# A change to a kernel

A Trainium2 kernel in Tile for eight cores. Each change is traced through the code before it is run; then its result is given, and at the end why.

## The inputs

From the reference program:

~~~python
kernel_name = 'mk_seq_postln_d1_jaxref_r8_f2b1ae'
~~~

The reference program's inputs, by name, type and shape, before any split over the cores:

~~~text
L0_attn_hidden_states: bfloat16 [2, 512, 512]
L0_attn_w_in: bfloat16 [1284, 512]
L0_attn_conv_w: bfloat16 [768, 4]
L0_attn_conv_b: bfloat16 [768]
L0_attn_A_log: bfloat16 [4]
L0_attn_D: bfloat16 [4]
L0_attn_dt_bias: bfloat16 [4]
L0_attn_w_out: bfloat16 [512, 512]
L0_attn_ln1_w: bfloat16 [512]
L0_attn_ln2_w: bfloat16 [512]
L0_attn_gate_w: bfloat16 [1792, 512]
L0_attn_up_w: bfloat16 [1792, 512]
L0_attn_down_w: bfloat16 [512, 1792]
L0_ffn_w_gate: bfloat16 [1376, 512]
L0_ffn_w_up: bfloat16 [1376, 512]
L0_ffn_w_down: bfloat16 [512, 1376]
~~~

## The kernel

This version passes the check below.

~~~python
import contextlib
import concourse.bass as bass
from concourse import mybir
ALL = ("core_a", "core_b", "hbm")
BF = mybir.dt.bfloat16
F32 = mybir.dt.float32
ACTF = mybir.ActivationFunctionType
OP = mybir.AluOpType
EPS = 1e-5
def input_shard_spec():
    return {
        "L0_attn_hidden_states": ("core_a", None, None),
        "L0_attn_A_log": (("core_b", "hbm"),),
        "L0_attn_D": (("core_b", "hbm"),),
        "L0_attn_dt_bias": (("core_b", "hbm"),),
        "L0_attn_w_out": (ALL, None),
        "L0_attn_gate_w": (ALL, None),
        "L0_attn_up_w": (ALL, None),
        "L0_attn_down_w": (ALL, None),
        "L0_ffn_w_gate": (ALL, None),
        "L0_ffn_w_up": (ALL, None),
        "L0_ffn_w_down": (ALL, None),
    }
def kernel(tc, ins, outs):
    with contextlib.ExitStack() as es:
        _body(es, tc, ins, outs)
def _body(es, tc, ins, outs):
    nc = tc.nc
    V, S, G, PE, SP = nc.vector, nc.scalar, nc.gpsimd, nc.tensor, nc.sync
    es.enter_context(nc.allow_non_contiguous_dma(reason="small parameter vectors"))
    pool = es.enter_context(tc.sbuf_pool(name="sb", bufs=1))
    psT = es.enter_context(tc.psum_pool(name="psT", bufs=2))
    psM = es.enter_context(tc.psum_pool(name="psM", bufs=6))
    es.enter_context(tc.manual_schedule())
    shared = dict(w_nat="q", fq="q", x_scaled="i", inter="i", gu_nat="s", sil="s", x_nat="g", gs="g", Am="a", fg="a", dg="f", finter="f", xo2="v", v2="v")
    def sb(shape, dtype, name):
        return pool.tile(shape, dtype, name=name, tag=shared.get(name, name))
    def trp():
        return psT.tile([128, 1024], BF, name="T", tag="T")
    def mmp():
        return psM.tile([128, 512], F32, name="mm", tag="mm")
    hid = ins["L0_attn_hidden_states"]
    w_in = ins["L0_attn_w_in"]
    wo_d = sb([128, 8, 256], BF, "wo_d")
    wa_d = sb([128, 8, 896], BF, "wa_d")
    wb_d = sb([128, 8, 896], BF, "wb_d")
    wd2 = sb([128, 8, 14 * 64], BF, "wd2")
    wd3 = sb([128, 8, 16 * 88], BF, "wd3")
    wd4 = sb([128, 8, 11 * 64], BF, "wd4")
    yr = sb([128, 8, 128], BF, "yr")
    fsr = sb([128, 8, 4], F32, "fsr")
    fin = sb([128, 8, 512], BF, "fin")
    xn_ = sb([128, 4, 512], BF, "x_nat")
    xr = hid[0, :, :].rearrange("(c p) d -> p c d", p=128)
    wn = sb([128, 4, 512], BF, "w_nat")
    SP.dma_start(out=xn_[:, 0:2, :], in_=xr[:, 0:2, :])
    S.dma_start(out=xn_[:, 2:4, :], in_=xr[:, 2:4, :])
    SP.dma_start(out=wn[:, 0:2, :], in_=w_in[512:768, :].rearrange("(j p) d -> p j d", p=128))
    h_s = SP.partition_id() % 4
    SP.dma_start(out=wn[:, 2, :], in_=w_in[bass.ds(h_s * 128 + 768, 128), :])
    SP.dma_start(out=wn[:, 3, :], in_=w_in[bass.ds(h_s * 128, 128), :])
    cw = sb([128, 3, 4], BF, "cw")
    cb = sb([128, 3], BF, "cb")
    SP.dma_start(out=cw[:, 0:2, :], in_=ins["L0_attn_conv_w"][0:256, :].rearrange("(j p) t -> p j t", p=128))
    SP.dma_start(out=cw[:, 2, :], in_=ins["L0_attn_conv_w"][bass.ds(h_s * 128 + 256, 128), :])
    gun = sb([112, 4, 512], BF, "gu_nat")
    S.preload_act_table_set("natural_log_exp_and_others")
    S.dma_start(out=gun[:, 0:2, :], in_=ins["L0_attn_gate_w"].rearrange("(j p) d -> p j d", p=112))
    SP.dma_start(out=gun[:, 2:4, :], in_=ins["L0_attn_up_w"].rearrange("(j p) d -> p j d", p=112))
    SP.dma_start(out=cb[:, 0:2], in_=ins["L0_attn_conv_b"][0:256].rearrange("(j p) -> p j", p=128))
    SP.dma_start(out=cb[:, 2:3], in_=ins["L0_attn_conv_b"][bass.ds(h_s * 128 + 256, 128)].unsqueeze(1))
    won = sb([64, 512], BF, "wo_nat")
    SP.dma_start(out=won[:], in_=ins["L0_attn_w_out"][:, :])
    x_own = sb([128, 512], BF, "x_own")
    SP.dma_start(out=x_own[:], in_=hid[0, bass.ds(h_s * 128, 128), :])
    fgn = sb([86, 4, 512], BF, "fg_nat")
    SP.dma_start(out=fgn[:, 0:2, :], in_=ins["L0_ffn_w_gate"].rearrange("(j p) d -> p j d", p=86))
    SP.dma_start(out=fgn[:, 2:4, :], in_=ins["L0_ffn_w_up"].rearrange("(j p) d -> p j d", p=86))
    fdn = sb([64, 1376], BF, "fd_nat")
    SP.dma_start(out=fdn[:], in_=ins["L0_ffn_w_down"][:, :])
    dn = sb([64, 1792], BF, "d_nat")
    SP.dma_start(out=dn[:], in_=ins["L0_attn_down_w"][:, :])
    idt = sb([128, 128], BF, "idt")
    ones = sb([128, 512], BF, "ones")
    V.memset(idt[:], 0.0)
    G.affine_select(out=idt[:], in_=idt[:], compare_op=OP.not_equal, fill=1.0, base=0, pattern=[[-1, 128]], channel_multiplier=1)
    V.memset(ones[:], 1.0)
    neg = sb([128, 128], BF, "neg")
    V.memset(neg[:], 0.0)
    wdt = sb([128, 4], BF, "wdt")
    G.dma_start(out=wdt[:], in_=w_in[bass.ds(G.partition_id() % 4 + 1280, 1), :].rearrange("o (k p) -> p (o k)", p=128))
    ln1 = sb([128, 4], BF, "ln1")
    G.dma_start(out=ln1[:], in_=ins["L0_attn_ln1_w"].rearrange("(k p) -> p k", p=128))
    hp = sb([128, 3], BF, "hp")
    for i, n in enumerate(["L0_attn_A_log", "L0_attn_D", "L0_attn_dt_bias"]):
        G.dma_start(out=hp[:, i : i + 1], in_=ins[n][:].unsqueeze(0).to_broadcast([128, 1]))
    ln2 = sb([128, 4], BF, "ln2")
    G.dma_start(out=ln2[:], in_=ins["L0_attn_ln2_w"].rearrange("(k p) -> p k", p=128))
    trim = sb([128, 512], BF, "trim")
    G.affine_select(out=trim[:], in_=ones[:], compare_op=OP.is_ge, fill=0.0, base=0, pattern=[[1, 512]], channel_multiplier=-1)
    strict = sb([128, 128], BF, "strict")
    G.affine_select(out=strict[:], in_=ones[:, 0:128], compare_op=OP.is_gt, fill=0.0, base=0, pattern=[[-1, 128]], channel_multiplier=1)
    G.affine_select(out=neg[:], in_=neg[:], compare_op=OP.is_ge, fill=-30000.0, base=0, pattern=[[1, 128]], channel_multiplier=-1)
    onef = sb([128, 128], F32, "onef")
    V.memset(onef[:], 1.0)
    ysrc = sb([128, 8, 128], BF, "ysrc")
    V.memset(ysrc[:], 0.0)
    fsum = sb([128, 4], F32, "fsum")
    V.memset(fsum[:], 0.0)
    epsc = sb([128, 1], F32, "epsc")
    V.memset(epsc[:], EPS)
    mhalf = sb([128, 128], F32, "mhalf")
    V.memset(mhalf[:], -0.5)
    pre = sb([128, 3, 515], BF, "pre")
    V.memset(pre[:, :, 0:3], 0.0)
    src3 = sb([128, 16, 88], BF, "src3")
    V.memset(src3[:, 12:16, :], 0.0)
    fdq = sb([64, 11, 8, 16], BF, "fdq")
    V.memset(fdq[:, 10, :, :], 192.0)
    cc = es.enter_context(
        tc.collective(
            replica_groups=[list(range(8))],
            shared_outs=[wo_d[:], wa_d[:], wb_d[:], wd2[:], wd3[:], wd4[:], yr[:], fsr[:], fin[:]],
            sems=9,
        )
    )
    def bcast(dst, src, slot, pat="R p f -> S p R f", **kw):
        mode = kw or dict(repeat=pat)
        inc = cc.remote_dma_broadcast_einops(dst, src, remote_sem=cc.sems[slot], **mode)
        cc.wait_inc(cc.sems[slot], inc, acquire=[dst])
    def flat(t):
        return t[:].rearrange("p m s -> p (m s)")
    def warm(n):
        p = mmp()
        for _ in range(n):
            PE.matmul(p[:], ones[:, 0:128], ones[:], start=True, stop=True)
    warm(6)
    ss1 = sb([128, 4], F32, "ss1")
    rs1 = sb([128, 4], F32, "rs1")
    junk = sb([128, 512], BF, "junk")
    junk2 = sb([128, 512], BF, "junk2")
    xT = sb([128, 4, 512], BF, "xT")
    xs_ = sb([128, 4, 512], BF, "x_scaled")
    wT = sb([128, 4, 4, 128], BF, "wT")
    ln1f = sb([128, 4], F32, "ln1f")
    ln2f = sb([128, 4], F32, "ln2f")
    def wtrans(jj):
        t = trp()
        for j in range(2):
            for k in range(4):
                o = (k * 2 + j) * 128
                PE.transpose(t[:, o : o + 128], wn[:, 2 * jj + j, k * 128 : k * 128 + 128], idt[:])
        return t
    def xtrans(cp):
        t = trp()
        for c in range(2):
            for k in range(4):
                o = (k * 2 + c) * 128
                PE.transpose(t[:, o : o + 128], xs_[:, 2 * cp + c, k * 128 : k * 128 + 128], idt[:])
        return t
    def xstat(cp):
        c = 2 * cp
        S.activation(junk[:], xn_[:, c, :], ACTF.Square, accum_out=ss1[:, c : c + 1])
        V.tensor_tensor_reduce(junk2[:], xn_[:, c + 1, :], xn_[:, c + 1, :], 1.0, 0.0, OP.mult, OP.add, ss1[:, c + 1 : c + 2])
        S.activation(rs1[:, c : c + 2], ss1[:, c : c + 2], ACTF.Ln, bias=epsc[:], scale=1.0 / 512)
        S.activation(rs1[:, c : c + 2], rs1[:, c : c + 2], ACTF.Exp, scale=-0.5)
    def xscale(cp):
        for c in (2 * cp, 2 * cp + 1):
            V.tensor_scalar(xs_[:, c, :], xn_[:, c, :], rs1[:, c : c + 1], None, OP.mult)
    xstat(0)
    xscale(0)
    xstat(1)
    V.tensor_copy(ln1f[:], ln1[:])
    xscale(1)
    t0 = xtrans(0)
    t1 = wtrans(0)
    V.tensor_copy(xT[:, :, 0:256], t0[:].rearrange("p (k r) -> p k r", k=4))
    for k in range(4):
        S.activation(wT[:, k, 0:2, :], t1[:, k * 256 : k * 256 + 256].rearrange("p (j r) -> p j r", j=2), ACTF.Copy, scale=ln1f[:, k : k + 1])
    t2 = xtrans(1)
    V.tensor_copy(xT[:, :, 256:512], t2[:].rearrange("p (k r) -> p k r", k=4))
    t3 = wtrans(1)
    for k in range(4):
        S.activation(wT[:, k, 2:4, :], t3[:, k * 256 : k * 256 + 256].rearrange("p (j r) -> p j r", j=2), ACTF.Copy, scale=ln1f[:, k : k + 1])
    hpf = sb([128, 3], F32, "hpf")
    cwf = sb([128, 3, 4], F32, "cwf")
    cbf = sb([128, 3], F32, "cbf")
    wdl = sb([128, 4], BF, "wdl")
    V.tensor_tensor(wdl[:], wdt[:], ln1[:], OP.mult)
    V.tensor_copy(hpf[:], hp[:])
    V.tensor_copy(cwf[:], cw[:])
    V.tensor_copy(cbf[:], cb[:])
    V.tensor_copy(ln2f[:], ln2[:])
    dg = sb([128, 13, 128], BF, "dg")
    for b in (1, 2, 0):
        for tp in range(4):
            (G if b == 0 else V).tensor_scalar(dg[:, b * 4 + tp, :], idt[:], cwf[:, b, tp : tp + 1], None, OP.mult)
    G.tensor_scalar(dg[:, 12, :], idt[:], hpf[:, 1:2], None, OP.mult)
    eA = sb([128, 1], F32, "eA")
    S.activation(eA[:], hpf[:, 0:1], ACTF.Exp)
    dtp = mmp()
    for c in range(4):
        for k in range(4):
            PE.matmul(dtp[:, c : c + 1], xT[:, k, c * 128 : c * 128 + 128], wdl[:, k : k + 1], start=k == 0, stop=k == 3)
    au = sb([128, 4], F32, "au")
    dt = sb([128, 4], F32, "dt")
    ru = sb([128, 4], F32, "ru")
    S.activation(au[:], dtp[:, 0:4], ACTF.Abs, bias=hpf[:, 2:3])
    V.tensor_scalar(ru[:], dtp[:, 0:4], hpf[:, 2:3], 0.0, OP.add, OP.max)
    S.activation(au[:], au[:], ACTF.Exp, scale=-1.0)
    S.activation(au[:], au[:], ACTF.Ln, bias=1.0)
    V.tensor_tensor(dt[:], au[:], ru[:], OP.add)
    aa = sb([128, 4], F32, "aa")
    V.tensor_scalar(aa[:], dt[:], eA[:], -1.0, OP.mult, OP.mult)
    Am = sb([128, 4, 512], BF, "Am")
    act = sb([128, 3, 512], BF, "act")
    zs = sb([128, 512], BF, "zs")
    def proj(b):
        p = mmp()
        for k in range(4):
            PE.matmul(p[:], wT[:, k, b, :], xT[:, k, :], start=k == 0, stop=k == 3)
        return p
    def gutrans(half):
        t = trp()
        for k in range(4):
            for g in range(2):
                o = (k * 2 + g) * 112
                PE.transpose(t[:, o : o + 112], gun[:, 2 * g + half, k * 128 : k * 128 + 128], idt[0:112, 0:112])
        return t
    def conv(b):
        p = mmp()
        for tp in range(4):
            PE.matmul(p[:], dg[:, b * 4 + tp, :], pre[:, b, tp : tp + 512], start=tp == 0, stop=tp == 3)
        return p
    srcA = sb([128, 16, 56], BF, "srcA")
    srcB = sb([128, 16, 56], BF, "srcB")
    srcO = sb([128, 64, 4], BF, "srcO")
    pb = proj(1)
    V.tensor_copy(pre[:, 1, 3:515], pb[:])
    S.preload_act_table_set("silu_and_others")
    pc = proj(2)
    for c in range(4):
        V.tensor_scalar(Am[:, c, 0 : 512 - 128 * c], trim[:, 0 : 512 - 128 * c], aa[:, c : c + 1], None, OP.mult)
    V.tensor_copy(pre[:, 2, 3:515], pc[:])
    tA = gutrans(0)
    for k in range(4):
        S.activation(
            srcA[:, :, k * 14 : k * 14 + 14].rearrange("p m s -> p s m"),
            tA[:, k * 224 : k * 224 + 224].rearrange("p (s m) -> p s m", m=16),
            ACTF.Copy,
            scale=ln2f[:, k : k + 1],
        )
    bcast(wa_d[:], flat(srcA), 0)
    px = proj(0)
    V.tensor_copy(pre[:, 0, 3:515], px[:])
    tO = trp()
    for k in range(4):
        PE.transpose(tO[:, k * 64 : k * 64 + 64], won[:, k * 128 : k * 128 + 128], idt[0:64, 0:64])
    S.copy(srcO[:].rearrange("p c h -> p h c"), tO[:, 0:256].rearrange("p (h c) -> p h c", h=4))
    V.tensor_reduce(fsum[0:86, 0:1], fgn[:, 0:2, :], mybir.AxisListType.XY, OP.add, apply_absolute_value=True)
    V.tensor_reduce(fsum[0:86, 1:2], fgn[:, 2:4, :], mybir.AxisListType.XY, OP.add, apply_absolute_value=True)
    V.tensor_reduce(fsum[0:64, 2:3], fdn[:], mybir.AxisListType.X, OP.add, apply_absolute_value=True)
    bcast(fsr[:], fsum[:], 1)
    bcast(wo_d[:], flat(srcO), 2)
    cvb = conv(1)
    S.activation(act[:, 1, :], cvb[:], ACTF.Silu, bias=cbf[:, 1:2])
    cvc = conv(2)
    S.activation(act[:, 2, :], cvc[:], ACTF.Silu, bias=cbf[:, 2:3])
    offs = [(0, 0), (1, 0), (2, 0), (1, 384)]
    Lm = sb([128, 3, 512], BF, "Lm")
    segs = [mmp(), mmp(), mmp()]
    for i in range(4):
        n = 512 - 128 * i
        bank, o = offs[i]
        PE.matmul(segs[bank][:, o : o + n], strict[:], Am[:, i, 0:n], start=True, stop=False)
        for j in range(i + 1, 4):
            m = 512 - 128 * j
            PE.matmul(segs[bank][:, o + n - m : o + n], ones[:, 0:128], Am[:, j, 0:m], start=False, stop=False)
        PE.matmul(segs[bank][:, o : o + 128], idt[:], neg[:], start=False, stop=True)
    cvx = conv(0)
    S.activation(act[:, 0, :], cvx[:], ACTF.Silu, bias=cbf[:, 0:1])
    pz = proj(3)
    S.activation(zs[:], pz[:], ACTF.Silu)
    S.preload_act_table_set("natural_log_exp_and_others")
    for bank, n in ((0, 512), (1, 512), (2, 256)):
        S.activation(Lm[:, bank, 0:n], segs[bank][:, 0:n], ACTF.Exp)
    S.preload_act_table_set("silu_and_others")
    tB = gutrans(1)
    V.tensor_tensor(
        srcB[:].rearrange("p m (k s) -> p k s m", k=4),
        tB[:, 0:896].rearrange("p (k s m) -> p k s m", k=4, m=16),
        ln2[:].unsqueeze(2).unsqueeze(3).to_broadcast([128, 4, 14, 16]),
        OP.mult,
    )
    xdt = sb([128, 4, 128], BF, "xdt")
    t = trp()
    for c in range(4):
        PE.transpose(t[:, c * 128 : c * 128 + 128], act[:, 0, c * 128 : c * 128 + 128], idt[:])
    V.tensor_tensor(xdt[:], t[:, 0:512].rearrange("p (c r) -> p c r", c=4), dt[:].unsqueeze(2).to_broadcast([128, 4, 128]), OP.mult)
    atts = [mmp(), mmp(), mmp()]
    am = sb([128, 3, 512], BF, "am")
    for i in range(4):
        n = 512 - 128 * i
        bank, o = offs[i]
        PE.matmul(atts[bank][:, o : o + n], act[:, 1, i * 128 : i * 128 + 128], act[:, 2, i * 128 : 512], start=True, stop=True)
    xoT = sb([128, 4, 128], BF, "xoT")
    t = trp()
    for k in range(4):
        PE.transpose(t[:, k * 128 : k * 128 + 128], x_own[:, k * 128 : k * 128 + 128], idt[:])
    S.copy(xoT[:], t[:, 0:512])
    dp = sb([64, 14, 8, 16], BF, "d_perm")
    for q in range(2):
        V.tensor_copy(
            dp[:, 7 * q : 7 * q + 7, :, :].rearrange("p b r m -> p r b m"),
            dn[:].rearrange("p (r b m) -> p r b m", r=8, m=16)[:, :, 7 * q : 7 * q + 7, :],
        )
    for bank, n in ((0, 512), (1, 512), (2, 256)):
        V.tensor_tensor(am[:, bank, 0:n], atts[bank][:, 0:n], Lm[:, bank, 0:n], OP.mult)
    yp = mmp()
    PE.matmul(yp[:], dg[:, 12, :], act[:, 0, :], start=True, stop=False)
    for i in range(4):
        n = 512 - 128 * i
        bank, o = offs[i]
        PE.matmul(yp[:, 512 - n : 512], xdt[:, i, :], am[:, bank, o : o + n], start=False, stop=i == 3)
    b_v = V.partition_id() // 4
    V.tensor_tensor(ysrc[:, bass.ds(b_v * 4, 4), :], yp[:].rearrange("p (c r) -> p c r", c=4), zs[:].rearrange("p (c r) -> p c r", c=4), OP.mult)
    bcast(yr[:], ysrc[:], 3, rearrange="R p S f -> S p R f")
    bcast(wb_d[:], flat(srcB), 4)
    src2 = sb([128, 14 * 64], BF, "src2")
    t = trp()
    for bi in range(14):
        PE.transpose(t[:, bi * 64 : bi * 64 + 64], dp[:, bi, :, :].rearrange("p r m -> p (r m)"), idt[0:64, 0:64])
    S.copy(src2[:], t[:, 0:896])
    bcast(wd2[:], src2[:], 5)
    fst = sb([128, 4], F32, "fst")
    V.tensor_reduce(fst[:], fsr[:].rearrange("p r f -> p f r"), mybir.AxisListType.X, OP.add)
    fsp = mmp()
    PE.matmul(fsp[:, 0:4], onef[:], fst[:], start=True, stop=True)
    fsc = sb([128, 4], F32, "fsc")
    V.tensor_scalar(fsc[:], fsp[:, 0:4], 1.0 / (1376 * 512), None, OP.mult)
    finv = sb([128, 4], F32, "finv")
    V.tensor_scalar(finv[:], fsc[:], EPS, None, OP.add)
    V.reciprocal(finv[:], finv[:])
    fq = sb([86, 4, 512], BF, "fq")
    for i in range(2):
        V.tensor_scalar(fq[:, 2 * i : 2 * i + 2, :], fgn[:, 2 * i : 2 * i + 2, :], finv[0:86, i : i + 1], 192.0, OP.mult, OP.add)
        V.tensor_scalar(fq[:, 2 * i : 2 * i + 2, :], fq[:, 2 * i : 2 * i + 2, :], 193.0, 191.0, OP.min, OP.max)
    xo2 = sb([128, 512], F32, "xo2")
    G.tensor_scalar(xo2[:], x_own[:], 2.0, None, OP.mult)
    def fqtrans(kk):
        t = trp()
        for k in range(2):
            for m in range(4):
                o = k * 344 + m * 86
                PE.transpose(t[:, o : o + 86], fq[:, m, (2 * kk + k) * 128 : (2 * kk + k) * 128 + 128], idt[0:86, 0:86])
        tv = t[:, 0:688].rearrange("p (s c) -> p s c", s=4)
        d = src3[:, :, kk * 44 : kk * 44 + 44].rearrange("p m (s b) -> p s b m", b=11)
        S.activation(d[:, :, 0:10, :], tv[:, :, 0:160].rearrange("p s (b m) -> p s b m", m=16), ACTF.Copy, bias=-192.0)
        S.activation(d[:, :, 10, 0:12], tv[:, :, 160:172], ACTF.Copy, bias=-192.0)
    fqtrans(0)
    fqtrans(1)
    bcast(wd3[:], flat(src3), 6)
    b_t = PE.partition_id() // 4
    wov = wo_d[:].rearrange("p r (c h) -> p h (r c)", h=4)
    def ych(h):
        return yr[:, bass.ds(b_t * 4 + h, 1), :].rearrange("p o f -> p (o f)")
    opT = mmp()
    for k in range(4):
        for h in range(4):
            PE.matmul(opT[:, k * 128 : k * 128 + 128], wov[:, h, k * 128 : k * 128 + 128], ych(h), start=h == 0, stop=h == 3)
    h1T = sb([128, 4, 128], BF, "h1T")
    V.tensor_tensor(h1T[:], opT[:].rearrange("p (k r) -> p k r", k=4), xoT[:], OP.add)
    sq = sb([128, 4, 128], BF, "sq")
    S.activation(sq[:], h1T[:], ACTF.Square)
    op = mmp()
    for h in range(4):
        PE.matmul(op[:], ych(h), wov[:, h, :], start=h == 0, stop=h == 3)
    fdv = fdn[:].rearrange("p (r c) -> p r c", r=8)
    fd_o = fdq[:, 0:10, :, :].rearrange("p b r m -> p r b m")
    inter = sb([128, 14, 128], BF, "inter")
    sil = sb([128, 14, 128], BF, "sil")
    gs = sb([128, 14, 128], BF, "gs")
    rsB = sb([128, 128], F32, "rsB")
    rs2 = sb([128, 1], F32, "rs2")
    wav = wa_d[:].rearrange("p r (m s) -> p s (r m)", s=56)
    wbv = wb_d[:].rearrange("p r (m s) -> p s (r m)", s=56)
    def gu(p, g, lo, hi):
        for bi in range(lo, hi):
            w = wav if bi < 7 else wbv
            for k in range(4):
                PE.matmul(p[:, (bi - lo) * 128 : (bi - lo) * 128 + 128], w[:, (k * 2 + g) * 7 + bi % 7, :], h1T[:, k, :], start=k == 0, stop=k == 3)
    groups = [(0, 4), (4, 7), (7, 11), (11, 14)]
    xh = sb([128, 512], F32, "xh")
    src4 = sb([128, 11 * 64], BF, "src4")
    for gi, (lo, hi) in enumerate(groups):
        n = (hi - lo) * 128
        pg = mmp()
        gu(pg, 0, lo, hi)
        if gi == 0:
            ssp = mmp()
            for k in range(4):
                PE.matmul(ssp[:, 0:128], ones[:, 0:128], sq[:, k, :], start=k == 0, stop=k == 3)
            for k in range(4):
                PE.matmul(ssp[:, 128:129], sq[:, k, :], ones[:, 0:1], start=k == 0, stop=k == 3)
            rst = sb([128, 129], F32, "rst")
            V.tensor_scalar(rst[:], ssp[:, 0:129], 1.0 / 512, EPS, OP.mult, OP.add)
            G.tensor_tensor(rsB[:], rst[:, 0:128], mhalf[:], OP.pow)
            G.tensor_tensor(rs2[:], rst[:, 128:129], mhalf[:, 0:1], OP.pow)
        pu = mmp()
        gu(pu, 1, lo, hi)
        V.tensor_tensor(gs[:, lo:hi, :], pg[:, 0:n].rearrange("p (b r) -> p b r", r=128), rsB[:].unsqueeze(1).to_broadcast([128, hi - lo, 128]), OP.mult)
        S.activation(sil[:, lo:hi, :], gs[:, lo:hi, :], ACTF.Silu)
        if gi == 0:
            V.tensor_tensor(xh[:], op[:], xo2[:], OP.add)
            V.tensor_scalar(fd_o, fdv[:, :, 0:160].rearrange("p r (b m) -> p r b m", m=16), finv[0:64, 2:3], 192.0, OP.mult, OP.add)
            V.tensor_scalar(fdq[:, 10, :, 0:12], fdv[:, :, 160:172], finv[0:64, 2:3], 192.0, OP.mult, OP.add)
        V.tensor_tensor(inter[:, lo:hi, :], pu[:, 0:n].rearrange("p (b r) -> p b r", r=128), sil[:, lo:hi, :], OP.mult)
        if gi == 1:
            V.tensor_scalar(fdq[:], fdq[:], 193.0, 191.0, OP.min, OP.max)
        if gi == 2:
            t = trp()
            for bi in range(11):
                PE.transpose(t[:, bi * 64 : bi * 64 + 64], fdq[:, bi, :, :].rearrange("p r m -> p (r m)"), idt[0:64, 0:64])
            S.activation(src4[:], t[:, 0:704], ACTF.Copy, bias=-192.0)
            bcast(wd4[:], src4[:], 7)
    mp = mmp()
    for bi in range(14):
        PE.matmul(mp[:], inter[:, bi, :], wd2[:, :, bi * 64 : bi * 64 + 64], start=bi == 0, stop=bi == 13)
    def stats(v, name):
        st = sb([128, 6], F32, name + "st")
        mv = sb([128, 2], F32, name + "mv")
        ve = sb([128, 1], F32, name + "ve")
        rs = sb([128, 1], F32, name + "rs")
        V.bn_stats(st[:], v[:])
        V.bn_aggr(mv[:], st[:])
        V.tensor_scalar(ve[:], mv[:, 1:2], EPS, None, OP.add)
        G.tensor_tensor(rs[:], ve[:], mhalf[:, 0:1], OP.pow)
        return mv, rs
    v1 = sb([128, 512], F32, "v1")
    V.scalar_tensor_tensor(v1[:], mp[:], rs2[:], xh[:], OP.mult, OP.add)
    mv, rsa = stats(v1, "a")
    xc = sb([128, 512], BF, "xc")
    V.tensor_scalar(xc[:], v1[:], mv[:, 0:1], None, OP.subtract)
    xcT = sb([128, 4, 128], BF, "xcT")
    t = trp()
    for k in range(4):
        PE.transpose(t[:, k * 128 : k * 128 + 128], xc[:, k * 128 : k * 128 + 128], idt[:])
    V.tensor_copy(xcT[:], t[:, 0:512].rearrange("p (k r) -> p k r", k=4))
    x2 = sb([128, 512], F32, "x2")
    V.tensor_scalar(x2[:], v1[:], mv[:, 0:1], rsa[:], OP.subtract, OP.mult)
    ftot = sb([128, 1], F32, "ftot")
    V.tensor_scalar(ftot[:], fsc[:, 0:1], fsc[:, 1:2], fsc[:, 2:3], OP.mult, OP.mult)
    V.tensor_scalar(ftot[:], ftot[:], rsa[:], rsa[:], OP.mult, OP.mult)
    fgv = wd3[:].rearrange("p r (m s) -> p s (r m)", s=88)
    finter = sb([128, 11, 128], BF, "finter")
    fg = sb([128, 11, 128], BF, "fg")
    for lo, hi in ((0, 4), (4, 8), (8, 11)):
        pg, pu = mmp(), mmp()
        for g, p in ((0, pg), (1, pu)):
            for bi in range(lo, hi):
                for k in range(4):
                    PE.matmul(p[:, (bi - lo) * 128 : (bi - lo) * 128 + 128], fgv[:, (k * 2 + g) * 11 + bi, :], xcT[:, k, :], start=k == 0, stop=k == 3)
        n = (hi - lo) * 128
        S.copy(fg[:, lo:hi, :], pg[:, 0:n])
        V.tensor_tensor(finter[:, lo:hi, :], pu[:, 0:n].rearrange("p (b r) -> p b r", r=128), fg[:, lo:hi, :], OP.mult)
    fp = mmp()
    for bi in range(11):
        PE.matmul(fp[:], finter[:, bi, :], wd4[:, :, bi * 64 : bi * 64 + 64], start=bi == 0, stop=bi == 10)
    v2 = sb([128, 512], F32, "v2")
    V.scalar_tensor_tensor(v2[:], fp[:], ftot[:], x2[:], OP.mult, OP.add)
    mv2, rsb = stats(v2, "b")
    o2 = sb([128, 512], BF, "o2")
    V.tensor_scalar(o2[:], v2[:], mv2[:, 0:1], rsb[:], OP.subtract, OP.mult)
    bcast(fin[:], o2[:], 8)
    SP.dma_start(out=outs[0][:].flatten_outer_dims().rearrange("(r p) f -> p r f", p=128), in_=fin[:])
~~~

## The check

Each version is built for the chip and then run in the instruction-level simulator with its race detector on. The run must end, and the outputs must be finite and agree with the reference within bounds. A version can fail by a data race, a semaphore race, a deadlock, NaN or inf, wrong values, a read of memory that it has not written, or a refusal by the build. The simulator fills memory that was never written with NaN and refuses most reads of bytes that still belong to an earlier tile. Tile gives a tile its slot at its first write; tiles of one tag take their slots in the order in which the code first writes them, while other ready work may be reordered; a deadlock over slots is found when the kernel is built.

## Change 1, to the kernel above

~~~diff
--- before.py
+++ after.py
@@ -1,6 +1,13 @@
 import contextlib
 import concourse.bass as bass
 from concourse import mybir
+from concourse.kernels.custom_comms.operand import DstId, remote_transfer
+from concourse.libnrt import (
+    TRN2_NUM_CORES_PER_NODE,
+    PhysicalAddress,
+    get_dma_mask_from_physical,
+    logical_to_physical_core_id,
+)
 ALL = ("core_a", "core_b", "hbm")
 BF = mybir.dt.bfloat16
 F32 = mybir.dt.float32
@@ -61,12 +68,12 @@
     SP.dma_start(out=wn[:, 3, :], in_=w_in[bass.ds(h_s * 128, 128), :])
     cw = sb([128, 3, 4], BF, "cw")
     cb = sb([128, 3], BF, "cb")
-    SP.dma_start(out=cw[:, 0:2, :], in_=ins["L0_attn_conv_w"][0:256, :].rearrange("(j p) t -> p j t", p=128))
-    SP.dma_start(out=cw[:, 2, :], in_=ins["L0_attn_conv_w"][bass.ds(h_s * 128 + 256, 128), :])
     gun = sb([112, 4, 512], BF, "gu_nat")
     S.preload_act_table_set("natural_log_exp_and_others")
     S.dma_start(out=gun[:, 0:2, :], in_=ins["L0_attn_gate_w"].rearrange("(j p) d -> p j d", p=112))
     SP.dma_start(out=gun[:, 2:4, :], in_=ins["L0_attn_up_w"].rearrange("(j p) d -> p j d", p=112))
+    SP.dma_start(out=cw[:, 0:2, :], in_=ins["L0_attn_conv_w"][0:256, :].rearrange("(j p) t -> p j t", p=128))
+    SP.dma_start(out=cw[:, 2, :], in_=ins["L0_attn_conv_w"][bass.ds(h_s * 128 + 256, 128), :])
     SP.dma_start(out=cb[:, 0:2], in_=ins["L0_attn_conv_b"][0:256].rearrange("(j p) -> p j", p=128))
     SP.dma_start(out=cb[:, 2:3], in_=ins["L0_attn_conv_b"][bass.ds(h_s * 128 + 256, 128)].unsqueeze(1))
     won = sb([64, 512], BF, "wo_nat")
@@ -82,13 +89,12 @@
     SP.dma_start(out=dn[:], in_=ins["L0_attn_down_w"][:, :])
     idt = sb([128, 128], BF, "idt")
     ones = sb([128, 512], BF, "ones")
+    V.memset(ones[:], 1.0)
     V.memset(idt[:], 0.0)
     G.affine_select(out=idt[:], in_=idt[:], compare_op=OP.not_equal, fill=1.0, base=0, pattern=[[-1, 128]], channel_multiplier=1)
-    V.memset(ones[:], 1.0)
     neg = sb([128, 128], BF, "neg")
     V.memset(neg[:], 0.0)
     wdt = sb([128, 4], BF, "wdt")
-    G.dma_start(out=wdt[:], in_=w_in[bass.ds(G.partition_id() % 4 + 1280, 1), :].rearrange("o (k p) -> p (o k)", p=128))
     ln1 = sb([128, 4], BF, "ln1")
     G.dma_start(out=ln1[:], in_=ins["L0_attn_ln1_w"].rearrange("(k p) -> p k", p=128))
     hp = sb([128, 3], BF, "hp")
@@ -96,6 +102,7 @@
         G.dma_start(out=hp[:, i : i + 1], in_=ins[n][:].unsqueeze(0).to_broadcast([128, 1]))
     ln2 = sb([128, 4], BF, "ln2")
     G.dma_start(out=ln2[:], in_=ins["L0_attn_ln2_w"].rearrange("(k p) -> p k", p=128))
+    G.dma_start(out=wdt[:], in_=w_in[bass.ds(G.partition_id() % 4 + 1280, 1), :].rearrange("o (k p) -> p (o k)", p=128))
     trim = sb([128, 512], BF, "trim")
     G.affine_select(out=trim[:], in_=ones[:], compare_op=OP.is_ge, fill=0.0, base=0, pattern=[[1, 512]], channel_multiplier=-1)
     strict = sb([128, 128], BF, "strict")
@@ -109,7 +116,7 @@
     V.memset(fsum[:], 0.0)
     epsc = sb([128, 1], F32, "epsc")
     V.memset(epsc[:], EPS)
-    mhalf = sb([128, 128], F32, "mhalf")
+    mhalf = sb([128, 1], F32, "mhalf")
     V.memset(mhalf[:], -0.5)
     pre = sb([128, 3, 515], BF, "pre")
     V.memset(pre[:, :, 0:3], 0.0)
@@ -134,7 +141,7 @@
         p = mmp()
         for _ in range(n):
             PE.matmul(p[:], ones[:, 0:128], ones[:], start=True, stop=True)
-    warm(6)
+    warm(8)
     ss1 = sb([128, 4], F32, "ss1")
     rs1 = sb([128, 4], F32, "rs1")
     junk = sb([128, 512], BF, "junk")
@@ -162,21 +169,26 @@
         c = 2 * cp
         S.activation(junk[:], xn_[:, c, :], ACTF.Square, accum_out=ss1[:, c : c + 1])
         V.tensor_tensor_reduce(junk2[:], xn_[:, c + 1, :], xn_[:, c + 1, :], 1.0, 0.0, OP.mult, OP.add, ss1[:, c + 1 : c + 2])
-        S.activation(rs1[:, c : c + 2], ss1[:, c : c + 2], ACTF.Ln, bias=epsc[:], scale=1.0 / 512)
-        S.activation(rs1[:, c : c + 2], rs1[:, c : c + 2], ACTF.Exp, scale=-0.5)
     def xscale(cp):
         for c in (2 * cp, 2 * cp + 1):
             V.tensor_scalar(xs_[:, c, :], xn_[:, c, :], rs1[:, c : c + 1], None, OP.mult)
+    def xrs(cp):
+        c = 2 * cp
+        S.activation(rs1[:, c : c + 2], ss1[:, c : c + 2], ACTF.Ln, bias=epsc[:], scale=1.0 / 512)
+        S.activation(rs1[:, c : c + 2], rs1[:, c : c + 2], ACTF.Exp, scale=-0.5)
     xstat(0)
+    xrs(0)
+    xstat(1)
+    xrs(1)
+    t1 = wtrans(0)
     xscale(0)
-    xstat(1)
+    t0 = xtrans(0)
     V.tensor_copy(ln1f[:], ln1[:])
-    xscale(1)
-    t0 = xtrans(0)
-    t1 = wtrans(0)
-    V.tensor_copy(xT[:, :, 0:256], t0[:].rearrange("p (k r) -> p k r", k=4))
+    V.tensor_copy(ln2f[:], ln2[:])
     for k in range(4):
         S.activation(wT[:, k, 0:2, :], t1[:, k * 256 : k * 256 + 256].rearrange("p (j r) -> p j r", j=2), ACTF.Copy, scale=ln1f[:, k : k + 1])
+    xscale(1)
+    V.tensor_copy(xT[:, :, 0:256], t0[:].rearrange("p (k r) -> p k r", k=4))
     t2 = xtrans(1)
     V.tensor_copy(xT[:, :, 256:512], t2[:].rearrange("p (k r) -> p k r", k=4))
     t3 = wtrans(1)
@@ -190,31 +202,24 @@
     V.tensor_copy(hpf[:], hp[:])
     V.tensor_copy(cwf[:], cw[:])
     V.tensor_copy(cbf[:], cb[:])
-    V.tensor_copy(ln2f[:], ln2[:])
     dg = sb([128, 13, 128], BF, "dg")
     for b in (1, 2, 0):
         for tp in range(4):
-            (G if b == 0 else V).tensor_scalar(dg[:, b * 4 + tp, :], idt[:], cwf[:, b, tp : tp + 1], None, OP.mult)
+            (V if b == 1 else G).tensor_scalar(dg[:, b * 4 + tp, :], idt[:], cwf[:, b, tp : tp + 1], None, OP.mult)
     G.tensor_scalar(dg[:, 12, :], idt[:], hpf[:, 1:2], None, OP.mult)
     eA = sb([128, 1], F32, "eA")
     S.activation(eA[:], hpf[:, 0:1], ACTF.Exp)
-    dtp = mmp()
-    for c in range(4):
-        for k in range(4):
-            PE.matmul(dtp[:, c : c + 1], xT[:, k, c * 128 : c * 128 + 128], wdl[:, k : k + 1], start=k == 0, stop=k == 3)
+    act = sb([128, 3, 512], BF, "act")
+    zs = sb([128, 512], BF, "zs")
+    srcA = sb([128, 16, 56], BF, "srcA")
+    srcB = sb([128, 16, 56], BF, "srcB")
+    srcO = sb([128, 64, 4], BF, "srcO")
     au = sb([128, 4], F32, "au")
     dt = sb([128, 4], F32, "dt")
     ru = sb([128, 4], F32, "ru")
-    S.activation(au[:], dtp[:, 0:4], ACTF.Abs, bias=hpf[:, 2:3])
-    V.tensor_scalar(ru[:], dtp[:, 0:4], hpf[:, 2:3], 0.0, OP.add, OP.max)
-    S.activation(au[:], au[:], ACTF.Exp, scale=-1.0)
-    S.activation(au[:], au[:], ACTF.Ln, bias=1.0)
-    V.tensor_tensor(dt[:], au[:], ru[:], OP.add)
     aa = sb([128, 4], F32, "aa")
-    V.tensor_scalar(aa[:], dt[:], eA[:], -1.0, OP.mult, OP.mult)
     Am = sb([128, 4, 512], BF, "Am")
-    act = sb([128, 3, 512], BF, "act")
-    zs = sb([128, 512], BF, "zs")
+    Lm = sb([128, 3, 512], BF, "Lm")
     def proj(b):
         p = mmp()
         for k in range(4):
@@ -227,47 +232,53 @@
                 o = (k * 2 + g) * 112
                 PE.transpose(t[:, o : o + 112], gun[:, 2 * g + half, k * 128 : k * 128 + 128], idt[0:112, 0:112])
         return t
+    def guevac(src, t):
+        V.tensor_tensor(
+            src[:].rearrange("p m (k s) -> p k s m", k=4),
+            t[:, 0:896].rearrange("p (k s m) -> p k s m", k=4, m=16),
+            ln2[:].unsqueeze(2).unsqueeze(3).to_broadcast([128, 4, 14, 16]),
+            OP.mult,
+        )
     def conv(b):
         p = mmp()
         for tp in range(4):
             PE.matmul(p[:], dg[:, b * 4 + tp, :], pre[:, b, tp : tp + 512], start=tp == 0, stop=tp == 3)
         return p
-    srcA = sb([128, 16, 56], BF, "srcA")
-    srcB = sb([128, 16, 56], BF, "srcB")
-    srcO = sb([128, 64, 4], BF, "srcO")
+    tA = gutrans(0)
+    guevac(srcA, tA)
+    bcast(wa_d[:], flat(srcA), 0)
+    dtp = mmp()
+    for c in range(4):
+        for k in range(4):
+            PE.matmul(dtp[:, c : c + 1], xT[:, k, c * 128 : c * 128 + 128], wdl[:, k : k + 1], start=k == 0, stop=k == 3)
     pb = proj(1)
+    pc = proj(2)
+    S.activation(au[:], dtp[:, 0:4], ACTF.Abs, bias=hpf[:, 2:3])
+    S.activation(au[:], au[:], ACTF.Exp, scale=-1.0)
+    S.activation(au[:], au[:], ACTF.Ln, bias=1.0)
+    S.preload_act_table_set("silu_and_others")
+    V.tensor_scalar(ru[:], dtp[:, 0:4], hpf[:, 2:3], 0.0, OP.add, OP.max)
     V.tensor_copy(pre[:, 1, 3:515], pb[:])
-    S.preload_act_table_set("silu_and_others")
-    pc = proj(2)
+    V.tensor_tensor(dt[:], au[:], ru[:], OP.add)
+    V.tensor_scalar(aa[:], dt[:], eA[:], -1.0, OP.mult, OP.mult)
+    V.tensor_copy(pre[:, 2, 3:515], pc[:])
+    px = proj(0)
     for c in range(4):
         V.tensor_scalar(Am[:, c, 0 : 512 - 128 * c], trim[:, 0 : 512 - 128 * c], aa[:, c : c + 1], None, OP.mult)
-    V.tensor_copy(pre[:, 2, 3:515], pc[:])
-    tA = gutrans(0)
-    for k in range(4):
-        S.activation(
-            srcA[:, :, k * 14 : k * 14 + 14].rearrange("p m s -> p s m"),
-            tA[:, k * 224 : k * 224 + 224].rearrange("p (s m) -> p s m", m=16),
-            ACTF.Copy,
-            scale=ln2f[:, k : k + 1],
-        )
-    bcast(wa_d[:], flat(srcA), 0)
-    px = proj(0)
     V.tensor_copy(pre[:, 0, 3:515], px[:])
     tO = trp()
     for k in range(4):
         PE.transpose(tO[:, k * 64 : k * 64 + 64], won[:, k * 128 : k * 128 + 128], idt[0:64, 0:64])
     S.copy(srcO[:].rearrange("p c h -> p h c"), tO[:, 0:256].rearrange("p (h c) -> p h c", h=4))
-    V.tensor_reduce(fsum[0:86, 0:1], fgn[:, 0:2, :], mybir.AxisListType.XY, OP.add, apply_absolute_value=True)
-    V.tensor_reduce(fsum[0:86, 1:2], fgn[:, 2:4, :], mybir.AxisListType.XY, OP.add, apply_absolute_value=True)
-    V.tensor_reduce(fsum[0:64, 2:3], fdn[:], mybir.AxisListType.X, OP.add, apply_absolute_value=True)
-    bcast(fsr[:], fsum[:], 1)
     bcast(wo_d[:], flat(srcO), 2)
     cvb = conv(1)
     S.activation(act[:, 1, :], cvb[:], ACTF.Silu, bias=cbf[:, 1:2])
     cvc = conv(2)
     S.activation(act[:, 2, :], cvc[:], ACTF.Silu, bias=cbf[:, 2:3])
+    cvx = conv(0)
+    S.activation(act[:, 0, :], cvx[:], ACTF.Silu, bias=cbf[:, 0:1])
+    tB = gutrans(1)
     offs = [(0, 0), (1, 0), (2, 0), (1, 384)]
-    Lm = sb([128, 3, 512], BF, "Lm")
     segs = [mmp(), mmp(), mmp()]
     for i in range(4):
         n = 512 - 128 * i
@@ -277,21 +288,14 @@
             m = 512 - 128 * j
             PE.matmul(segs[bank][:, o + n - m : o + n], ones[:, 0:128], Am[:, j, 0:m], start=False, stop=False)
         PE.matmul(segs[bank][:, o : o + 128], idt[:], neg[:], start=False, stop=True)
-    cvx = conv(0)
-    S.activation(act[:, 0, :], cvx[:], ACTF.Silu, bias=cbf[:, 0:1])
     pz = proj(3)
     S.activation(zs[:], pz[:], ACTF.Silu)
     S.preload_act_table_set("natural_log_exp_and_others")
     for bank, n in ((0, 512), (1, 512), (2, 256)):
         S.activation(Lm[:, bank, 0:n], segs[bank][:, 0:n], ACTF.Exp)
-    S.preload_act_table_set("silu_and_others")
-    tB = gutrans(1)
-    V.tensor_tensor(
-        srcB[:].rearrange("p m (k s) -> p k s m", k=4),
-        tB[:, 0:896].rearrange("p (k s m) -> p k s m", k=4, m=16),
-        ln2[:].unsqueeze(2).unsqueeze(3).to_broadcast([128, 4, 14, 16]),
-        OP.mult,
-    )
+    guevac(srcB, tB)
+    V.tensor_reduce(fsum[0:86, 0:1], fgn[:, 0:2, :], mybir.AxisListType.XY, OP.add, apply_absolute_value=True)
+    V.tensor_reduce(fsum[0:86, 1:2], fgn[:, 2:4, :], mybir.AxisListType.XY, OP.add, apply_absolute_value=True)
     xdt = sb([128, 4, 128], BF, "xdt")
     t = trp()
     for c in range(4):
@@ -308,12 +312,6 @@
     for k in range(4):
         PE.transpose(t[:, k * 128 : k * 128 + 128], x_own[:, k * 128 : k * 128 + 128], idt[:])
     S.copy(xoT[:], t[:, 0:512])
-    dp = sb([64, 14, 8, 16], BF, "d_perm")
-    for q in range(2):
-        V.tensor_copy(
-            dp[:, 7 * q : 7 * q + 7, :, :].rearrange("p b r m -> p r b m"),
-            dn[:].rearrange("p (r b m) -> p r b m", r=8, m=16)[:, :, 7 * q : 7 * q + 7, :],
-        )
     for bank, n in ((0, 512), (1, 512), (2, 256)):
         V.tensor_tensor(am[:, bank, 0:n], atts[bank][:, 0:n], Lm[:, bank, 0:n], OP.mult)
     yp = mmp()
@@ -324,27 +322,22 @@
         PE.matmul(yp[:, 512 - n : 512], xdt[:, i, :], am[:, bank, o : o + n], start=False, stop=i == 3)
     b_v = V.partition_id() // 4
     V.tensor_tensor(ysrc[:, bass.ds(b_v * 4, 4), :], yp[:].rearrange("p (c r) -> p c r", c=4), zs[:].rearrange("p (c r) -> p c r", c=4), OP.mult)
+    V.tensor_reduce(fsum[0:64, 2:3], fdn[:], mybir.AxisListType.X, OP.add, apply_absolute_value=True)
     bcast(yr[:], ysrc[:], 3, rearrange="R p S f -> S p R f")
+    bcast(fsr[:], fsum[:], 1)
     bcast(wb_d[:], flat(srcB), 4)
+    dp = sb([64, 14, 8, 16], BF, "d_perm")
+    for q in range(2):
+        V.tensor_copy(
+            dp[:, 7 * q : 7 * q + 7, :, :].rearrange("p b r m -> p r b m"),
+            dn[:].rearrange("p (r b m) -> p r b m", r=8, m=16)[:, :, 7 * q : 7 * q + 7, :],
+        )
     src2 = sb([128, 14 * 64], BF, "src2")
     t = trp()
     for bi in range(14):
         PE.transpose(t[:, bi * 64 : bi * 64 + 64], dp[:, bi, :, :].rearrange("p r m -> p (r m)"), idt[0:64, 0:64])
     S.copy(src2[:], t[:, 0:896])
     bcast(wd2[:], src2[:], 5)
-    fst = sb([128, 4], F32, "fst")
-    V.tensor_reduce(fst[:], fsr[:].rearrange("p r f -> p f r"), mybir.AxisListType.X, OP.add)
-    fsp = mmp()
-    PE.matmul(fsp[:, 0:4], onef[:], fst[:], start=True, stop=True)
-    fsc = sb([128, 4], F32, "fsc")
-    V.tensor_scalar(fsc[:], fsp[:, 0:4], 1.0 / (1376 * 512), None, OP.mult)
-    finv = sb([128, 4], F32, "finv")
-    V.tensor_scalar(finv[:], fsc[:], EPS, None, OP.add)
-    V.reciprocal(finv[:], finv[:])
-    fq = sb([86, 4, 512], BF, "fq")
-    for i in range(2):
-        V.tensor_scalar(fq[:, 2 * i : 2 * i + 2, :], fgn[:, 2 * i : 2 * i + 2, :], finv[0:86, i : i + 1], 192.0, OP.mult, OP.add)
-        V.tensor_scalar(fq[:, 2 * i : 2 * i + 2, :], fq[:, 2 * i : 2 * i + 2, :], 193.0, 191.0, OP.min, OP.max)
     xo2 = sb([128, 512], F32, "xo2")
     G.tensor_scalar(xo2[:], x_own[:], 2.0, None, OP.mult)
     def fqtrans(kk):
@@ -357,9 +350,6 @@
         d = src3[:, :, kk * 44 : kk * 44 + 44].rearrange("p m (s b) -> p s b m", b=11)
         S.activation(d[:, :, 0:10, :], tv[:, :, 0:160].rearrange("p s (b m) -> p s b m", m=16), ACTF.Copy, bias=-192.0)
         S.activation(d[:, :, 10, 0:12], tv[:, :, 160:172], ACTF.Copy, bias=-192.0)
-    fqtrans(0)
-    fqtrans(1)
-    bcast(wd3[:], flat(src3), 6)
     b_t = PE.partition_id() // 4
     wov = wo_d[:].rearrange("p r (c h) -> p h (r c)", h=4)
     def ych(h):
@@ -375,13 +365,26 @@
     op = mmp()
     for h in range(4):
         PE.matmul(op[:], ych(h), wov[:, h, :], start=h == 0, stop=h == 3)
+    fst = sb([128, 4], F32, "fst")
+    V.tensor_reduce(fst[:], fsr[:].rearrange("p r f -> p f r"), mybir.AxisListType.X, OP.add)
+    fsp = mmp()
+    PE.matmul(fsp[:, 0:4], onef[:], fst[:], start=True, stop=True)
+    fsc = sb([128, 4], F32, "fsc")
+    V.tensor_scalar(fsc[:], fsp[:, 0:4], 1.0 / (1376 * 512), None, OP.mult)
+    finv = sb([128, 4], F32, "finv")
+    V.tensor_scalar(finv[:], fsc[:], EPS, None, OP.add)
+    V.reciprocal(finv[:], finv[:])
+    fq = sb([86, 4, 512], BF, "fq")
+    for i in range(2):
+        V.tensor_scalar(fq[:, 2 * i : 2 * i + 2, :], fgn[:, 2 * i : 2 * i + 2, :], finv[0:86, i : i + 1], 192.0, OP.mult, OP.add)
+        V.tensor_scalar(fq[:, 2 * i : 2 * i + 2, :], fq[:, 2 * i : 2 * i + 2, :], 193.0, 191.0, OP.min, OP.max)
     fdv = fdn[:].rearrange("p (r c) -> p r c", r=8)
     fd_o = fdq[:, 0:10, :, :].rearrange("p b r m -> p r b m")
     inter = sb([128, 14, 128], BF, "inter")
     sil = sb([128, 14, 128], BF, "sil")
     gs = sb([128, 14, 128], BF, "gs")
-    rsB = sb([128, 128], F32, "rsB")
-    rs2 = sb([128, 1], F32, "rs2")
+    rsB = sb([128, 129], F32, "rsB")
+    rs2 = rsB[:, 128:129]
     wav = wa_d[:].rearrange("p r (m s) -> p s (r m)", s=56)
     wbv = wb_d[:].rearrange("p r (m s) -> p s (r m)", s=56)
     def gu(p, g, lo, hi):
@@ -403,12 +406,12 @@
             for k in range(4):
                 PE.matmul(ssp[:, 128:129], sq[:, k, :], ones[:, 0:1], start=k == 0, stop=k == 3)
             rst = sb([128, 129], F32, "rst")
-            V.tensor_scalar(rst[:], ssp[:, 0:129], 1.0 / 512, EPS, OP.mult, OP.add)
-            G.tensor_tensor(rsB[:], rst[:, 0:128], mhalf[:], OP.pow)
-            G.tensor_tensor(rs2[:], rst[:, 128:129], mhalf[:, 0:1], OP.pow)
+            S.activation(rst[:], ssp[:, 0:129], ACTF.Ln, bias=epsc[:], scale=1.0 / 512)
+            S.activation(rsB[:], rst[:], ACTF.Exp, scale=-0.5)
+            S.preload_act_table_set("silu_and_others")
         pu = mmp()
         gu(pu, 1, lo, hi)
-        V.tensor_tensor(gs[:, lo:hi, :], pg[:, 0:n].rearrange("p (b r) -> p b r", r=128), rsB[:].unsqueeze(1).to_broadcast([128, hi - lo, 128]), OP.mult)
+        V.tensor_tensor(gs[:, lo:hi, :], pg[:, 0:n].rearrange("p (b r) -> p b r", r=128), rsB[:, 0:128].unsqueeze(1).to_broadcast([128, hi - lo, 128]), OP.mult)
         S.activation(sil[:, lo:hi, :], gs[:, lo:hi, :], ACTF.Silu)
         if gi == 0:
             V.tensor_tensor(xh[:], op[:], xo2[:], OP.add)
@@ -417,6 +420,10 @@
         V.tensor_tensor(inter[:, lo:hi, :], pu[:, 0:n].rearrange("p (b r) -> p b r", r=128), sil[:, lo:hi, :], OP.mult)
         if gi == 1:
             V.tensor_scalar(fdq[:], fdq[:], 193.0, 191.0, OP.min, OP.max)
+        if gi == 1:
+            fqtrans(0)
+            fqtrans(1)
+            bcast(wd3[:], flat(src3), 6)
         if gi == 2:
             t = trp()
             for bi in range(11):
@@ -426,6 +433,7 @@
     mp = mmp()
     for bi in range(14):
         PE.matmul(mp[:], inter[:, bi, :], wd2[:, :, bi * 64 : bi * 64 + 64], start=bi == 0, stop=bi == 13)
+    warm(5)
     def stats(v, name):
         st = sb([128, 6], F32, name + "st")
         mv = sb([128, 2], F32, name + "mv")
@@ -434,10 +442,10 @@
         V.bn_stats(st[:], v[:])
         V.bn_aggr(mv[:], st[:])
         V.tensor_scalar(ve[:], mv[:, 1:2], EPS, None, OP.add)
-        G.tensor_tensor(rs[:], ve[:], mhalf[:, 0:1], OP.pow)
+        G.tensor_tensor(rs[:], ve[:], mhalf[:], OP.pow)
         return mv, rs
     v1 = sb([128, 512], F32, "v1")
-    V.scalar_tensor_tensor(v1[:], mp[:], rs2[:], xh[:], OP.mult, OP.add)
+    V.scalar_tensor_tensor(v1[:], mp[:], rs2, xh[:], OP.mult, OP.add)
     mv, rsa = stats(v1, "a")
     xc = sb([128, 512], BF, "xc")
     V.tensor_scalar(xc[:], v1[:], mv[:, 0:1], None, OP.subtract)
@@ -471,5 +479,28 @@
     mv2, rsb = stats(v2, "b")
     o2 = sb([128, 512], BF, "o2")
     V.tensor_scalar(o2[:], v2[:], mv2[:, 0:1], rsb[:], OP.subtract, OP.mult)
-    bcast(fin[:], o2[:], 8)
-    SP.dma_start(out=outs[0][:].flatten_outer_dims().rearrange("(r p) f -> p r f", p=128), in_=fin[:])
+    def phys(lg, node):
+        return logical_to_physical_core_id(lg, node, trn_type="TRN2")
+    n_node = TRN2_NUM_CORES_PER_NODE
+    same = all(phys(lg, 0) == phys(lg, 1) for lg in range(n_node))
+    for arm in tc.SwitchCoreId([mybir.EngineType.Pool], n=n_node if same else 4 * n_node):
+        rank, node = arm.logical % 8, arm.node_id_4
+        first = arm.logical % n_node - rank
+        dst = phys(first, node)
+        pa = PhysicalAddress.from_phys(dst)
+        cc.remote_dma_fused(
+            [
+                remote_transfer(
+                    dst_ids=[DstId(rid=pa.rid, pnc=pa.pnc)],
+                    dma_engine_mask=get_dma_mask_from_physical(arm.pa.phys, dst),
+                    remote_sem=cc.sems[8].sem,
+                    src=o2[:],
+                    dst=fin[:, rank, :],
+                )
+            ]
+        )
+        if rank == 0:
+            inc = sum(bin(get_dma_mask_from_physical(phys(first + r, node), dst)).count("1") for r in range(8))
+            cc.wait_inc(cc.sems[8], inc, acquire=[fin[:]])
+    with tc.If(SP.partition_id() == 0):
+        SP.dma_start(out=outs[0][:].flatten_outer_dims().rearrange("(r p) f -> p r f", p=128), in_=fin[:])
~~~

### Trace

1. Hunks in order.
 - Imports: `remote_transfer`, `DstId`, core-id helpers.
 - The `cw` loads move behind `gu_nat` on SP; the `ones` memset moves before `idt`; the `wdt` load moves to the end of the Pool loads.
 - `mhalf` shrinks from [128,128] to [128,1]; `warm(6)` becomes `warm(8)`.
 - `xstat` splits into `xstat`/`xrs`; `wtrans(0)` runs before `xtrans(0)` (tag T); the `ln2f` copy moves up.
 - `dg` blocks 8..11 move from Vector to Pool.
 - `dtp`, projections, `gutrans(0)` reorder (tag mm, tag T); `srcA` is evacuated by Vector through `guevac`.
 - `fsum` reductions and broadcast slot 1 move after slot 3; `dp` moves after slot 4; `cvx` goes before `segs`; `tB` goes before `segs`; one silu preload goes.
 - The `fst`..`fq` block moves after `op`; `fqtrans` and slot 6 move into `gi == 1`.
 - `rsB` becomes [128,129] with `rs2` its last column, computed by Scalar Ln/Exp.
 - `warm(5)` after `mp`.
 - Slot 8 becomes a fused transfer to rank 0, and only core 0 stores.

2. Loads and constants. `cw` is read by `V.tensor_copy(cwf[:], cw[:])`, still later than both DMAs. `wdt` is read by `wdl`, later than its DMA. `ones` is written before `trim`, `strict` and `warm(8)`. Each closes by code order, from which Tile draws its dependencies.

3. Tag T, two slots. Tile order: t1, t0, t2, t3, tA, tO, tB, xdt's t, xoT's t, src2's t, two from `fqtrans`, src4's t, xcT's t. t2 takes t1's slot: the Scalar `wT` copies of t1 need `ln1f`, which Vector writes before `xscale(1)`. t3 follows t0's `xT` copy. tA follows t2's copy. tO follows t3's Scalar copies. tB follows tA, freed by `guevac(srcA, tA)`. xdt's t follows tO, freed by `S.copy(srcO...)`. xoT's t follows tB: does its reader come too late? `guevac(srcB, tB)` stands before the xdt transposes and needs only tB and `ln2`, so it runs. No cycle.

4. Tag mm, six slots. Order: warm 1, dtp 2, pb 3, pc 4, px 5, cvb 6, cvc 7, cvx 8, segs 9 to 11, pz 12, atts 13 to 15, yp 16, opT 17, op 18, fsp 19, pg 20, ssp 21, pu 22, pg 23, pu 24.
 Tile 8 waits for dtp, read by `ACTF.Abs` and `ru`, both earlier. Tiles 9, 10, 11 wait for the three `pre` copies, earlier in Vector's order. Tile 12 waits for cvb's Silu. Tiles 15 and 16 wait for pz and segs 0, freed by the `zs` Silu and the first `Lm` Exp call before the atts matmuls. Tile 17 likely waits for segs 1, likewise. Tile 24 takes the slot of fsp, freed by `fsc` before the loop. The final `warm(5)` tile has no reader and needs a slot of an earlier, finished group tile; `mp` keeps its own. No deadlock is found.

5. Vector against Scalar in the dt chain. Vector does `guevac`, `ru`, `pre` block 1, then `dt`, which needs `au`. Scalar's `au` needs only dtp and `hpf`. PE issues dtp, pb, pc before px; px needs slot 5, new. `Am` needs `aa`, which needs `eA`, an earlier Exp. It closes by a straight chain.

6. Does `guevac(srcA, tA)` give the same layout? Transposes land at `(k * 2 + g) * 112`, and 112 = 7 × 16, so the view (k, s, m) has s = 14 per k. Destination column k*14+s at row m is what the removed Scalar copy wrote. The `ln2` factor is per partition and k in both. Vector has one PSUM input and one SBUF input, which respects the Trainium skill's PSUM page limit of one tensor input from PSUM. Values hold.

7. `xstat`/`xrs`: Square and reduce write `ss1` columns 0..1, Ln/Exp read them; then columns 2..3. `xscale(0)` reads `rs1` columns 0..1 and stands after `xrs(0)`. All written first.

8. `dg` on Pool: blocks 8..11 read `idt` and `cwf` in SBUF, output in SBUF, so no PSUM operand. They precede `conv(2)` in code. `finter` reuses tag "f" only after `yp`, the last `dg` reader. Closed.

9. `fsum` and slot 1. All three columns are reduced before `bcast(fsr[:], fsum[:], 1)`; the remaining partitions come from the memset. On every core the send's data need `fgn`, `fdn` and Vector work that needs no remote data, and nothing of `yr`: the reductions and `ysrc` are local. So the consumer `fst` cannot wait in a circle across cores. `fsc`, `finv`, `fq` all precede their readers. `fq` takes tag "q" after `wtrans(1)`.

10. `fqtrans` in `gi == 1`. It reads `fq`, done before the loop; `src3` rows 12..16 were zeroed, and the b = 10 part fills m 0..11, so all 1408 columns are written before slot 6 sends. `fgv` reads `wd3` later. PE reads nothing of `wd3` before that, so no cycle.

11. `rsB`. `rst` = Ln(ssp/512 + EPS) and `rsB` = Exp(-0.5·rst), the same function as the power -0.5. ssp columns 0..128 are all written. `rs2 = rsB[:, 128:129]` is taken before the write: is that a read? It is only an access pattern; the read is in `v1`, after the Exp. `rs2` without `[:]` is already a pattern, legal as a [128,1] fp32 scalar. The `gs` operand is narrowed to `rsB[:, 0:128]`, matching 128 columns. Table sets: the natural-log set is active since before `Lm`; Copy and Square are between, and silu is preloaded after the Exp. The Trainium skill's ScalarE page puts exp and ln in that one set.

12. `mhalf[:]` in `stats` is [128,1] against `ve` [128,1]; equal shapes, and no wide reader remains.

13. The final gather. Each arm sends `o2` to `fin[:, rank, :]` on the group's first core. For group 0: ranks 0, 1, ..., 4, ..., 7 give `first` = 0 and disjoint 512-column rows, so no two writers meet. Logical core 9 would have rank 1, first 8. All eight rows of `fin` on core 0 are filled, rank 0's own included.
 Could the wait count be wrong? `inc` sums the set bits of the mask from `first + r` to `dst`, r 0..7, which is the mask each sender passes. So the total equals the increments, if one mask bit is one increment; the helper's internals are not printed. Only slot 8's semaphore is used, so no other increment can meet this wait. `acquire=[fin[:]]` orders the SP read behind it.

14. Arms with rank above 0 issue no wait, and their `fin` stays unfilled. Is it read there? `with tc.If(SP.partition_id() == 0):` keeps the store to core 0, whose arm has rank 0 and waits. So no unfilled `fin` is read.

15. Output on cores 1..7 is no longer stored. Whether the check takes the output from core 0 or from every core is left out of the printed lines; no output spec is printed. Core 0's store covers all 1024 rows, so the full result exists once.

16. `o2` is never rewritten after its send, so no write follows the outgoing read.

17. Weighing. Slots, order, table sets and layouts close. The riskiest new access is the SP store of `fin`, closed by the `cc.wait_inc` in the rank 0 arm and the `tc.If`. What stays open is the reading of outputs on the other cores and the builder's treatment of a wait in one arm. No printed line shows a fault; the forecast is a pass.

Verdict before the run: it passes the check (chance of passing: 71 in 100).

### Result

The version passed the check.

## Why change 1 passed

A near version read memory that it had not written, or went out of bounds:

~~~text
concourse.bass_interp.WorkerFailure: Worker process crashed during simulation: 3 (exit code 1), 4 (exit code 1), 5 (exit code 1), 7 (exit code 1), 8 (exit code 1)
Worker 3 raised RuntimeError: Attempt to read data for sbuf tensor fin_113 (id: 14) accessed memory that's uninitialized
(The other workers' errors are in this exception's `raised`, and on stderr.)
~~~

From that version to this one:

~~~diff
--- before.py
+++ after.py
@@ -503,3 +503,4 @@
             inc = sum(bin(get_dma_mask_from_physical(phys(first + r, node), dst)).count("1") for r in range(8))
             cc.wait_inc(cc.sems[8], inc, acquire=[fin[:]])
-    SP.dma_start(out=outs[0][:].flatten_outer_dims().rearrange("(r p) f -> p r f", p=128), in_=fin[:])
+    with tc.If(SP.partition_id() == 0):
+        SP.dma_start(out=outs[0][:].flatten_outer_dims().rearrange("(r p) f -> p r f", p=128), in_=fin[:])
~~~

The easiest place to break was the end. In the earlier kernel `bcast(fin[:], o2[:], 8)` filled `fin` on every core, so every core could store it. Now each arm pushes `o2` only to `dst = phys(first, node)`, into `fin[:, rank, :]`, so only the rank 0 core's `fin` receives data. `cc.wait_inc(..., acquire=[fin[:]])` under `if rank == 0` executes nothing itself; it makes that core's later read of `fin` wait for the declared total. `inc` sums the bits of the same masks that the eight senders pass.

The near version differs only in the store: there `SP.dma_start(..., in_=fin[:])` ran on every core. Its message names `fin_113` as uninitialized for worker 3, and five workers crashed: 3, 4, 5, 7 and 8. The message prints no rank, but worker 3 cannot be the rank 0 core, whose read waits for all eight rows. The store stands after the arms, where a dependent waits for the largest count over the arms. The join pads the arms that announced less up to that count, so on the other seven cores the store was not held by it and met a `fin` that nobody writes. `with tc.If(SP.partition_id() == 0):` keeps the store on the one core that all eight rows reach. The deciding rule, that memory must be written before it is read, comes from the check's text and the message; that the rows land only on core 0 comes from the code.

The trace in hindsight. The forecast was right, and step 14 decided it: it names the unfilled `fin` and the `tc.If` that guards it.

Step 1 is wrong that the `fsum` reductions move after slot 3. Only `bcast(fsr[:], fsum[:], 1)` does; all three reductions stand before `bcast(yr[:], ysrc[:], 3, ...)`.

Step 4's numbered list stops at tile 24 and leaves out the tiles of groups 2 and 3 and the later ones.

Step 10 says rows 12..16 of `src3` were zeroed; the slice `12:16` covers rows 12 to 15, which is all that the b = 10 part needs.

Step 9 says "after `wtrans(1)`" for tag "q", which holds.

Step 13 rested on unprinted helper internals for the count, and step 15 on an unprinted output rule. The pass settles both for this check: the count was met and core 0's store was enough. Step 17's doubt about a wait in one arm is settled too. Behaviour on a chip is not run.

To carry over. When a broadcast to all cores becomes a gather to one, check that every later read of the destination is confined to the core that receives it and ordered behind that core's declared count.
